# A change to a kernel

A Trainium2 kernel in Tile for eight cores. Each change is traced through the code before it is run; then its result is given, and at the end why.

## The inputs

From the reference program:

~~~python
kernel_name = 'mk_prb_d1_jaxref_r8_0e0523'
~~~

The reference program's inputs, by name, type and shape, before any split over the cores:

~~~text
L0_attn_x: bfloat16 [32, 256, 128]
L0_attn_Wq: bfloat16 [128, 128]
L0_attn_bq: bfloat16 [128]
L0_attn_Wk: bfloat16 [128, 128]
L0_attn_bk: bfloat16 [128]
L0_attn_Wv: bfloat16 [128, 128]
L0_attn_bv: bfloat16 [128]
L0_attn_Wl: bfloat16 [128, 128]
L0_attn_bl: bfloat16 [128]
L0_attn_Wo: bfloat16 [128, 128]
L0_attn_bo: bfloat16 [128]
L0_ffn_gate_w: bfloat16 [128, 8]
L0_ffn_gate_b: bfloat16 [8]
L0_ffn_w1: bfloat16 [8, 128, 512]
L0_ffn_b1: bfloat16 [8, 512]
L0_ffn_w2: bfloat16 [8, 512, 128]
L0_ffn_b2: bfloat16 [8, 128]
L0_ffn_ln_g: bfloat16 [128]
L0_ffn_ln_b: bfloat16 [128]
~~~

## The kernel

This version passes the check below.

~~~python
import numpy as np
import concourse.bass as bass
from concourse import mybir
from concourse.libnrt import PhysicalAddress, get_dma_mask_from_physical, logical_to_physical_core_id
dt = mybir.dt
AF = mybir.ActivationFunctionType
ALU = mybir.AluOpType
AX = mybir.AxisListType
BF, F32, I32 = dt.bfloat16, dt.float32, dt.int32
SHARD = ("core_a", "core_b", "hbm")
NT = 8
NB = 4
NS = 23
CSH = 40.0
def input_shard_spec():
    return {"L0_attn_x": (SHARD, None, None)}
def bc(ap, axis, shape):
    return ap.unsqueeze(axis).to_broadcast(shape)
def kernel(tc, ins, outs):
    nc = tc.nc
    out = outs[0][:, :, :]
    g = {k.replace("L0_attn_", "").replace("L0_ffn_", ""): v[tuple(slice(None) for _ in v.shape)] for k, v in ins.items()}
    from contextlib import ExitStack
    with ExitStack() as es:
        sp = es.enter_context(tc.sbuf_pool(name="sb", bufs=1))
        rot = es.enter_context(tc.sbuf_pool(name="rot", bufs=3))
        ps_s = es.enter_context(tc.psum_pool(name="ps_s", bufs=2))
        ps_al = es.enter_context(tc.psum_pool(name="ps_al", bufs=1))
        ps_g = es.enter_context(tc.psum_pool(name="ps_g", bufs=1))
        ps_y = es.enter_context(tc.psum_pool(name="ps_y", bufs=1))
        dp = es.enter_context(tc.tile_pool(name="dp", bufs=1, space=bass.MemoryType.DRAM))
        def T(shape, dtype=F32, name=None):
            return sp.tile(shape, dtype, name=name)
        nc.scalar.preload_act_table_set("natural_log_exp_and_others")
        x_sb = T([128, NT, 128], BF, "x_sb")
        xv = g["x"].rearrange("b (p h) d -> p b h d", h=2)
        x4 = x_sb[:].rearrange("p (b h) d -> p b h d", h=2)
        wk = T([128, 128], BF, "wk"); wl = T([128, 128], BF, "wl"); wq = T([128, 128], BF, "wq")
        wv = T([128, 128], BF, "wv"); wo = T([128, 128], BF, "wo"); gw = T([128, 8], BF, "gw")
        bcol = T([128, 3], BF, "bcol")
        nc.sync.dma_start(out=x4[:, 0:1], in_=xv[:, 0:1])
        nc.sync.dma_start(out=wk[:], in_=g["Wk"])
        nc.sync.dma_start(out=wl[:], in_=g["Wl"])
        nc.sync.dma_start(out=wq[:], in_=g["Wq"])
        nc.sync.dma_start(out=bcol[:, 0:1], in_=g["bq"].unsqueeze(1))
        nc.sync.dma_start(out=wv[:], in_=g["Wv"])
        nc.sync.dma_start(out=x4[:, 1:4], in_=xv[:, 1:4])
        nc.sync.dma_start(out=gw[:], in_=g["gate_w"])
        gbb = T([128, 8], BF, "gbb")
        nc.sync.dma_start(out=gbb[:], in_=g["gate_b"].partition_broadcast(128))
        w1 = T([128, 8, 512], BF, "w1"); w1r = T([128, 8, 512], BF, "w1r"); w2 = T([128, 8, 4, 128], BF, "w2")
        nc.sync.dma_start(out=w1[:], in_=g["w1"].rearrange("e d f -> d e f"))
        nc.sync.dma_start(out=w1r[:], in_=g["w1"][:, 127, :].partition_broadcast(128))
        nc.sync.dma_start(out=bcol[:, 1:2], in_=g["bv"].unsqueeze(1))
        nc.sync.dma_start(out=bcol[:, 2:3], in_=g["bl"].unsqueeze(1))
        nc.sync.dma_start(out=wo[:], in_=g["Wo"])
        crow = T([1, 3, 128], BF, "crow")
        for i, n in enumerate(("bo", "ln_b", "ln_g")):
            nc.sync.dma_start(out=crow[:, i, :], in_=g[n].unsqueeze(0))
        b2p = T([128, 8, 128], BF, "b2p")
        nc.vector.memset(b2p[:], 0.0)
        nc.sync.dma_start(out=b2p[0:1], in_=g["b2"].unsqueeze(0))
        xs = dp.tile([NT * 128, 128], BF, name="xs")
        def load_w2():
            nc.sync.dma_start(out=w2[:], in_=g["w2"].rearrange("e (c f) d -> f e c d", f=128))
        ident_np = np.eye(128, dtype=np.float32)
        ident = T([128, 128], BF, "ident")
        iop = T([128, 128], F32, "iop")
        nc.gpsimd.iota(iop[:], [[1, 128]], base=0, channel_multiplier=-1, allow_small_or_imprecise_dtypes=True)
        nc.vector.tensor_scalar(ident[:], iop[:], 0.0, None, op0=ALU.is_equal)
        utri = T([128, 128], BF, "utri")
        nc.vector.tensor_scalar(utri[:], iop[:], 0.0, None, op0=ALU.is_gt)
        ones = T([128, 128], BF, "ones")
        nc.vector.memset(ones[:], 1.0)
        iota8 = T([128, 8], F32, "iota8")
        nc.gpsimd.iota(iota8[:], [[1, 8]], base=0, channel_multiplier=0, allow_small_or_imprecise_dtypes=True)
        pcol = T([128, 1], I32, "pcol")
        nc.gpsimd.iota(pcol[:], [[0, 1]], base=0, channel_multiplier=1)
        pc2 = T([128, 1], I32, "pc2")
        nc.vector.tensor_scalar(pc2[:], pcol[:], 3, 3, op0=ALU.logical_shift_right, op1=ALU.bitwise_and)
        pc2f = T([128, 1], F32, "pc2f")
        nc.vector.tensor_copy(pc2f[:], pc2[:])
        msk = T([128, 4], F32, "msk"); mskb = T([128, 4], BF, "mskb")
        nc.vector.tensor_scalar(msk[:], iota8[:, 0:4], pc2f[:], None, op0=ALU.is_equal)
        nc.vector.tensor_scalar(mskb[:], iota8[:, 0:4], pc2f[:], None, op0=ALU.is_equal)
        pcolf = T([128, 1], F32, "pcolf")
        nc.vector.tensor_copy(pcolf[:], pcol[:])
        st = T([128, NT, 6], F32, "st"); mv = T([128, NT, 2], F32, "mv")
        lnv = T([128, NT], F32, "lnv"); rstd = T([128, NT], F32, "rstd")
        epsc = T([128, 1], F32, "epsc")
        nc.vector.memset(epsc[:], 1e-5)
        xn = T([128, NT, 128], BF, "xn")
        xnT = T([128, NT * 128], BF, "xnT")
        xT = T([128, NT * 128], BF, "xT")
        def stats(t0, t1):
            for t in range(t0, t1):
                nc.vector.bn_stats(st[:, t, :], x_sb[:, t, :])
            for t in range(t0, t1):
                nc.vector.bn_aggr(mv[:, t, :], st[:, t, :])
        def ln_rstd(t0, t1):
            nc.scalar.activation(lnv[:, t0:t1], mv[:, t0:t1, 1], AF.Ln, bias=epsc[:])
            nc.scalar.activation(rstd[:, t0:t1], lnv[:, t0:t1], AF.Exp, scale=-0.5)
        def ln_x(eng, t0, t1):
            for t in range(t0, t1):
                eng.tensor_scalar(xn[:, t, :], x_sb[:, t, :], mv[:, t, 0:1], rstd[:, t:t + 1],
                                  op0=ALU.subtract, op1=ALU.mult)
        def ln_t(t0, t1):
            p = ps_y.tile([128, t1 - t0, 128], BF, name="ptr", tag="y0")
            for t in range(t0, t1):
                nc.tensor.transpose(p[:, t - t0, :], xn[:, t, :], ident[:])
            nc.vector.tensor_copy(xnT[:, t0 * 128:t1 * 128], p[:].rearrange("p a b -> p (a b)"))
        wT = T([128, 2, 128], BF, "wT")
        wkl = T([128, 2, 128], BF, "wkl")
        bqc = T([128, 1], F32, "bqc")
        bvb = T([128, 128], BF, "bvb")
        def wprep():
            p = ps_g.tile([128, 2, 128], BF, name="pw", tag="g")
            nc.tensor.transpose(p[:, 0, :], wk[:], ident[:])
            nc.scalar.copy(wT[:, 0, :], p[:, 0, :])
            nc.vector.tensor_copy(bqc[:], bcol[:, 0:1])
            p2 = ps_al.tile([128, 256], F32, name="pw2", tag="al")
            nc.tensor.matmul(p2[:, 0:128], lhsT=wT[:, 0, :], rhs=wl[:], start=True, stop=True)
            nc.scalar.copy(wkl[:, 0, :], p2[:, 0:128])
        def wprep_v():
            p = ps_g.tile([128, 2, 128], BF, name="pwv", tag="g")
            nc.tensor.transpose(p[:, 1, :], wv[:], ident[:])
            nc.scalar.copy(wT[:, 1, :], p[:, 1, :])
            p2 = ps_al.tile([128, 256], F32, name="pwv2", tag="al")
            nc.tensor.matmul(p2[:, 128:256], lhsT=wT[:, 1, :], rhs=wl[:], start=True, stop=True)
            nc.scalar.copy(wkl[:, 1, :], p2[:, 128:256])
        qT = T([128, NT * 128], BF, "qT")
        kT = T([128, NT * 128], BF, "kT")
        kz = T([128, 4, NT * 128], BF, "kz")
        vx = T([128, NT, 16, 9], BF, "vx")
        nc.gpsimd.memset(vx[:, :, :, 8:9], 1.0)
        def proj_qk(b):
            s, e = b * 256, b * 256 + 256
            p = ps_y.tile([128, 512], F32, name="pk", tag="y1")
            p2 = p
            if b == 0:
                p2 = ps_y.tile([128, 512], F32, name="pq", tag="y0")
            nc.tensor.matmul(p[:, 0:256], lhsT=wkl[:, 0, :], rhs=xnT[:, s:e], start=True, stop=True)
            nc.tensor.matmul(p2[:, 256:512], lhsT=wq[:], rhs=xnT[:, s:e], start=True, stop=True)
            if b == 0:
                nc.scalar.activation(qT[:, s:e], p2[:, 256:512], AF.Identity, bias=bqc[:])
                nc.vector.tensor_scalar(kz[:, 0, s:e], p[:, 0:256], msk[:, 0:1], None, op0=ALU.mult)
                nc.scalar.copy(kT[:, s:e], p[:, 0:256])
                for i in range(1, 4):
                    nc.vector.tensor_scalar(kz[:, i, s:e], kT[:, s:e], msk[:, i:i + 1], None, op0=ALU.mult)
            else:
                nc.vector.tensor_copy(kT[:, s:e], p[:, 0:256])
                nc.vector.tensor_scalar(qT[:, s:e], p[:, 256:512], bqc[:], None, op0=ALU.add)
                for i in range(4):
                    nc.vector.tensor_scalar(kz[:, i, s:e], kT[:, s:e], msk[:, i:i + 1], None, op0=ALU.mult)
        def proj_v(b):
            pv = ps_y.tile([128, 512], F32, name="pv", tag="y1")
            for h in range(2):
                t = 2 * b + h
                nc.tensor.matmul(pv[:, h * 128:h * 128 + 128], lhsT=xnT[:, t * 128:t * 128 + 128],
                                 rhs=wkl[:, 1, :], start=True, stop=True)
            nc.vector.tensor_copy(vx[:, 2 * b:2 * b + 2, :, 0:8].rearrange("p t h d -> p (t h) d"),
                                  pv[:, 0:256].rearrange("p (a d) -> p a d", d=8))
        attnT = T([128, NB, 256], BF, "attnT")
        scale = 1.0 / np.sqrt(8.0)
        cshc = T([128, 1], F32, "cshc")
        nc.vector.memset(cshc[:], -CSH)
        def qk(b, u):
            jp, i = u // 4, u % 4
            s_ps = ps_s.tile([128, 2, 512], F32, name="s_ps", tag="s")
            for kb in range(2):
                for jj in range(2):
                    j = 2 * jp + jj
                    nc.tensor.matmul(s_ps[:, jj, kb * 256:kb * 256 + 256],
                                     lhsT=kz[32 * j:32 * j + 32, i, b * 256 + kb * 128:b * 256 + kb * 128 + 128],
                                     rhs=qT[32 * j:32 * j + 32, b * 256:b * 256 + 256], start=True, stop=True)
            P = rot.tile([128, 2, 512], BF, name="P", tag="P")
            nc.scalar.activation(P[:].rearrange("p a b -> p (a b)"), s_ps[:].rearrange("p a b -> p (a b)"),
                                 AF.Exp, scale=scale, bias=cshc[:])
            return P
        def av(b, u, P, o_ps):
            jp, i = u // 4, u % 4
            for jj in range(2):
                h = 4 * (2 * jp + jj) + i
                for qh in range(2):
                    for kb in range(2):
                        nc.tensor.matmul(o_ps[:, qh, h, :], lhsT=P[:, jj, kb * 256 + qh * 128:kb * 256 + qh * 128 + 128],
                                         rhs=vx[:, 2 * b + kb, h, :], start=(kb == 0), stop=(kb == 1))
        o_sb = T([128, NB, 2, 128], BF, "o_sb")
        def norm(b, o_ps):
            r = rot.tile([128, 2, 16], F32, name="rcp", tag="rcp")
            nc.vector.reciprocal(r[:], o_ps[:, :, :, 8])
            nc.vector.tensor_tensor(o_sb[:, b].rearrange("p t (h d) -> p (t h) d", d=8),
                                    o_ps[:, :, :, 0:8].rearrange("p t h d -> p (t h) d"),
                                    bc(r[:].rearrange("p t h -> p (t h)"), 2, [128, 32, 8]), op=ALU.mult)
        def norm_t(b):
            pt = ps_g.tile([128, 2, 128], BF, name="pot", tag="g")
            for h in range(2):
                nc.tensor.transpose(pt[:, h, :], o_sb[:, b, h, :], ident[:])
            nc.vector.tensor_copy(attnT[:, b, :], pt[:].rearrange("p a b -> p (a b)"))
        class Attn:
            def __init__(self, b, u):
                self.b, self.u = b, u
            def produce(self):
                self.P = qk(self.b, self.u)
            def consume(self):
                if self.u == 0:
                    als[self.b] = ps_al.tile([128, 2, 16, 9], F32, name="al", tag="al")
                av(self.b, self.u, self.P, als[self.b])
                if self.u == 7:
                    norm(self.b, als[self.b])
        als = {}
        iotaC = T([128, 8], F32, "iotaC")
        nc.gpsimd.iota(iotaC[:], [[128, 8]], base=0, channel_multiplier=0, allow_small_or_imprecise_dtypes=True)
        L8 = T([128, 8, 8], F32, "L8")
        nc.vector.tensor_tensor(L8[:], bc(iota8[:], 2, [128, 8, 8]), bc(iota8[:], 1, [128, 8, 8]), op=ALU.is_ge)
        iot23 = T([1, NS], F32, "iot23")
        nc.gpsimd.iota(iot23[:], [[1, NS]], base=0, channel_multiplier=0, allow_small_or_imprecise_dtypes=True)
        stok = T([128, NS], F32, "stok"); sprob = T([128, NS], F32, "sprob"); stok_i = T([128, NS], I32, "stok_i")
        xsl = T([128, NS, 128], BF, "xsl")
        iof = T([128, 128], F32, "iof")
        nc.gpsimd.iota(iof[:], [[1, 128]], base=0, channel_multiplier=0, allow_small_or_imprecise_dtypes=True)
        iob = T([128, 128], BF, "iob")
        nc.vector.tensor_copy(iob[:], iof[:])
        t128 = T([128, 16], F32, "t128")
        nc.gpsimd.iota(t128[:], [[0, 2], [128, NT]], base=0, channel_multiplier=0, allow_small_or_imprecise_dtypes=True)
        eid_i = T([1, NS], I32, "eid_i")
        prob = T([128, 2, NT], F32, "prob")
        S3 = [128, NT, 8]
        S4 = [128, 2, NT, 8]
        S8 = [128, 8, 8]
        R = {}
        def xt_t():
            p = ps_y.tile([128, NT, 128], BF, name="ptr2", tag="y0")
            for t in range(NT):
                nc.tensor.transpose(p[:, t, :], x_sb[:, t, :], ident[:])
            nc.vector.tensor_copy(xT[:], p[:].rearrange("p a b -> p (a b)"))
        def route_gate():
            pg = R["pg"] = ps_y.tile([128, 512], F32, name="pg", tag="y1")
            for t in range(NT):
                nc.tensor.matmul(pg[:, t * 8:t * 8 + 8], lhsT=xT[:, t * 128:t * 128 + 128], rhs=gw[:], start=True, stop=True)
            nc.tensor.matmul(pg[:, 64:72], lhsT=ones[:], rhs=gw[:], start=True, stop=True)
        cs = T([128, 8], F32, "cs"); lg = T(S3, F32, "lg"); lg2 = T(S3, F32, "lg2"); lg3 = T(S3, F32, "lg3"); lg4 = T(S3, F32, "lg4")
        mx = T(S3, F32, "mx"); mi = T(S3, dt.uint32, "mi"); mif = T([128, 2, NT], F32, "mif")
        oh = T(S4, F32, "oh"); cum = T(S3, BF, "cum"); dv = T([128, NT], F32, "dv"); ex = T([128, NT], F32, "ex")
        ex1 = T([128, NT], F32, "ex1")
        def route_top():
            pg = R["pg"]
            nc.vector.tensor_copy(cs[:], pg[:, 64:72])
            nc.vector.tensor_tensor(lg[:], bc(mv[:, :, 0], 2, S3), bc(cs[:], 1, S3), op=ALU.mult)
            nc.vector.tensor_tensor(lg2[:], pg[:, 0:64].rearrange("p (t e) -> p t e", e=8), lg[:], op=ALU.subtract)
            nc.vector.tensor_tensor(lg3[:], lg2[:], bc(rstd[:], 2, S3), op=ALU.mult)
            nc.vector.tensor_tensor(lg4[:], lg3[:], bc(gbb[:], 1, S3), op=ALU.add)
            for t in range(NT):
                nc.vector.max(mx[:, t, :], lg4[:, t, :])
            for t in range(NT):
                nc.vector.max_index(mi[:, t, :], mx[:, t, :], lg4[:, t, :])
            nc.vector.tensor_tensor(dv[:], mx[:, :, 1], mx[:, :, 0], op=ALU.subtract)
            nc.vector.tensor_copy(mif[:], mi[:].rearrange("p t k -> p k t")[:, 0:2, :])
            nc.scalar.activation(ex[:], dv[:], AF.Exp, scale=1.0 / 0.9)
            nc.vector.tensor_tensor(oh[:].rearrange("p k t e -> p (k t) e"),
                                    bc(mif[:].rearrange("p k t -> p (k t)"), 2, [128, 16, 8]),
                                    bc(iota8[:], 1, [128, 16, 8]), op=ALU.is_equal)
            nc.vector.tensor_tensor(cum[:], oh[:, 0], oh[:, 1], op=ALU.add)
        def route_count():
            c2 = cum[:].rearrange("p t e -> p (t e)")
            pn = R["pn"] = ps_g.tile([128, 512], F32, name="pn", tag="g")
            for t in range(NT):
                nc.tensor.matmul(pn[:, 0:8], lhsT=ones[:], rhs=cum[:, t, :], start=(t == 0), stop=(t == NT - 1))
            pp = R["pp"] = ps_y.tile([128, 512], F32, name="pp", tag="y1")
            nc.tensor.matmul(pp[:, 0:64], lhsT=utri[:], rhs=c2, start=True, stop=False)
            for t in range(1, NT):
                nc.tensor.matmul(pp[:, 8 * t:64], lhsT=ones[:], rhs=c2[:, 0:64 - 8 * t], start=False, stop=(t == NT - 1))
        nn = T([128, 8], F32, "nn"); ccm = T(S8, F32, "ccm"); ct = T([128, 8], F32, "ct"); cl = T(S8, F32, "cl")
        en = T([128, 8], F32, "en"); sbt = T([128, 8], F32, "sbt"); pos = T(S3, F32, "pos"); po = T(S4, F32, "po")
        sl = T([128, 16], F32, "sl"); sl_i = T([128, 16], I32, "sl_i"); lt = T([128, 2, 16], I32, "lt"); ltf = T([128, 2, 16], F32, "ltf")
        ohl = T([128, 16, 128], BF, "ohl"); oht = T([128, 16, NS], BF, "oht"); rr = T([128, 16, 3, NS], BF, "rr")
        ee = T([1, NS, 8], F32, "ee"); ef = T([1, NS], F32, "ef")
        def route_slot():
            pn, pp = R["pn"], R["pp"]
            nc.vector.tensor_copy(nn[:], pn[:, 0:8])
            nc.vector.tensor_tensor(ccm[:], bc(nn[:], 2, S8), bc(iotaC[:], 1, S8), op=ALU.is_gt)
            nc.vector.tensor_reduce(ct[:], ccm[:], AX.X, ALU.add)
            nc.vector.tensor_tensor(cl[:], bc(ct[:], 1, S8), L8[:], op=ALU.mult)
            nc.vector.tensor_reduce(en[:], cl[:], AX.X, ALU.add)
            nc.vector.tensor_tensor(sbt[:], en[:], ct[:], op=ALU.subtract)
            nc.vector.scalar_tensor_tensor(pos[:], bc(sbt[:], 1, S3), 128.0, pp[:, 0:64].rearrange("p (t e) -> p t e", e=8),
                                           op0=ALU.mult, op1=ALU.add)
            nc.vector.tensor_tensor(po[:], oh[:], bc(pos[:], 1, S4), op=ALU.mult)
            nc.vector.tensor_reduce(sl[:], po[:].rearrange("p k t e -> p (k t) e"), AX.X, ALU.add)
            nc.vector.tensor_copy(sl_i[:], sl[:])
            nc.vector.tensor_scalar(lt[:, 0, :], sl_i[:], 127, None, op0=ALU.bitwise_and)
            nc.vector.tensor_scalar(lt[:, 1, :], sl_i[:], 7, None, op0=ALU.logical_shift_right)
            nc.vector.tensor_scalar(ex1[:], ex[:], 1.0, None, op0=ALU.add)
            nc.vector.tensor_copy(ltf[:], lt[:])
            nc.vector.reciprocal(prob[:, 0, :], ex1[:])
            nc.vector.tensor_tensor(oht[:], bc(ltf[:, 1, :], 2, [128, 16, NS]), bc(iof[:, 0:NS], 1, [128, 16, NS]), op=ALU.is_equal)
            nc.vector.tensor_tensor(prob[:, 1, :], prob[:, 0, :], ex[:], op=ALU.mult)
            nc.vector.tensor_scalar(rr[:, :, 0, :], oht[:], pcolf[:], None, op0=ALU.mult)
            nc.vector.tensor_tensor(rr[:, :, 1, :], oht[:], bc(t128[:], 2, [128, 16, NS]), op=ALU.mult)
            nc.vector.tensor_tensor(rr[:, :, 2, :], oht[:], bc(prob[:].rearrange("p k t -> p (k t)"), 2, [128, 16, NS]), op=ALU.mult)
            for kt in range(16):
                nc.vector.tensor_scalar(ohl[:, kt, :], iob[:], ltf[:, 0, kt:kt + 1], None, op0=ALU.is_equal)
        tlo = T([128, NS], F32, "tlo")
        def route_list():
            pz = R["pz"] = ps_y.tile([128, 3, NS], F32, name="pz", tag="y1")
            for kt in range(16):
                nc.tensor.matmul(pz[:].rearrange("p a n -> p (a n)"), lhsT=ohl[:, kt, :], rhs=rr[:, kt].rearrange("p a n -> p (a n)"),
                                 start=(kt == 0), stop=(kt == 15))
            nc.vector.tensor_copy(tlo[:], pz[:, 0, :])
            nc.vector.tensor_tensor(stok_i[:], tlo[:], pz[:, 1, :], op=ALU.add)
            for i in range(NS):
                nc.gpsimd.indirect_dma_start(xsl[:, i, :], None, xs[:], bass.IndirectOffsetOnAxis(stok_i[:, i:i + 1], 0))
            nc.vector.tensor_copy(stok[:], stok_i[:])
            nc.vector.tensor_copy(sprob[:], pz[:, 2, :])
            nc.vector.tensor_tensor(ee[:], bc(iot23[:], 2, [1, NS, 8]), bc(en[0:1, :], 1, [1, NS, 8]), op=ALU.is_ge)
            nc.vector.tensor_reduce(ef[:], ee[:], AX.X, ALU.add)
            nc.vector.tensor_scalar(eid_i[:], ef[:], 7.0, None, op0=ALU.min)
        w1f = T([128, 8, 512], BF, "w1f")
        w1v = w1f[:].rearrange("p e f -> p (e f)")
        w2f = w2[:].rearrange("p e c d -> p (e c d)")
        b2f = b2p[:].rearrange("p e d -> p (e d)")
        xgT = T([128, NS, 128], BF, "xgT")
        nc.gpsimd.memset(xgT[96:128], 1.0)
        hT = T([128, NS, 512], BF, "hT")
        ye = T([128, NS, 128], BF, "ye")
        iot_t = T([128, 1024], dt.float16, "iot_t")
        nc.gpsimd.iota(iot_t[:], [[1, 1024]], base=0, channel_multiplier=0, allow_small_or_imprecise_dtypes=True)
        def w1prep(a, z):
            for e in range(a, z):
                nc.vector.tensor_tensor(w1f[:, e, :], w1[:, e, :], w1r[:, e, :], op=ALU.subtract)
        def w1bias():
            nc.sync.dma_start(out=w1f[127:128, :, :], in_=g["b1"].unsqueeze(0))
        def gather(a, z):
            p = ps_g.tile([128, 4, 128], BF, name="pxg", tag="g")
            for i in range(a, z):
                nc.tensor.transpose(p[:, i - a, :], xsl[:, i, :], ident[:])
            nc.vector.tensor_copy(xgT[0:127, a:z, :], p[0:127, 0:z - a, :])
        class Ffn:
            def __init__(self, a, z):
                self.a, self.z = a, z
            def produce(self):
                a, z = self.a, self.z
                h_ps = ps_s.tile([128, 2, 512], F32, name="h_ps", tag="s")
                for i in range(a, z):
                    v = nc.tensor.value_load(eid_i[0:1, i:i + 1], min_val=0, max_val=7)
                    for c in range(4):
                        nc.tensor.matmul(h_ps[:, i - a, c * 128:c * 128 + 128], lhsT=w1v[:, bass.ds(v * 512 + c * 128, 128)],
                                         rhs=xgT[:, i, :], start=True, stop=True)
                nc.scalar.activation(hT[:, a:z, :].rearrange("p a b -> p (a b)"), h_ps[:, 0:z - a].rearrange("p a b -> p (a b)"), AF.Gelu)
            def consume(self):
                down(self.a, self.z)
        def down(a, z):
            ye_ps = ps_g.tile([128, 4, 128], F32, name="ye_ps", tag="g")
            for i in range(a, z):
                v = nc.tensor.value_load(eid_i[0:1, i:i + 1], min_val=0, max_val=7)
                for c in range(4):
                    nc.tensor.matmul(ye_ps[:, i - a, :], lhsT=hT[:, i, c * 128:c * 128 + 128],
                                     rhs=w2f[:, bass.ds(v * 512 + c * 128, 128)], start=(c == 0), stop=False)
                nc.tensor.matmul(ye_ps[:, i - a, :], lhsT=ones[:], rhs=b2f[:, bass.ds(v * 128, 128)], start=False, stop=True)
            nc.vector.tensor_copy(ye[:, a:z, :], ye_ps[:, 0:z - a, :])
        def combine(i, yy):
            cm = rot.tile([128, 1024], BF, name="cm", tag="cm")
            nc.vector.tensor_scalar(cm[:], iot_t[:], stok[:, i:i + 1], sprob[:, i:i + 1], op0=ALU.is_equal, op1=ALU.mult)
            for t in range(NT):
                nc.tensor.matmul(yy[t // 4][:, t % 4, :], lhsT=cm[:, t * 128:t * 128 + 128], rhs=ye[:, i, :],
                                 start=(i == 0 and t % 4 == 0), stop=(i == NS - 1), skip_group_check=True)
        zz = T([128, NT, 128], F32, "zz")
        gB = T([128, 128], F32, "gB"); cB = T([128, 128], F32, "cB")
        xc = T([128, NT, 128], F32, "xc")
        def consts():
            p0 = ps_g.tile([128, 8], F32, name="pbv", tag="g")
            nc.tensor.matmul(p0[:, 0:1], lhsT=wl[:], rhs=bcol[:, 1:2], start=True, stop=True)
            blf = T([128, 1], F32, "blf"); bvlc = T([128, 1], F32, "bvlc")
            nc.vector.tensor_copy(blf[:], bcol[:, 2:3])
            nc.vector.tensor_scalar(bvlc[:], p0[:, 0:1], blf[:], None, op0=ALU.add)
            nc.vector.tensor_scalar(bvb[:], ones[:], bvlc[:], None, op0=ALU.mult)
            p = ps_g.tile([128, 512], F32, name="pc", tag="g")
            nc.tensor.matmul(p[:, 0:128], lhsT=ones[0:1, :], rhs=crow[0:1, 2, :], start=True, stop=True)
            nc.tensor.matmul(p[:, 128:256], lhsT=bvb[:], rhs=wo[:], start=True, stop=False)
            nc.tensor.matmul(p[:, 128:256], lhsT=ones[0:1, :], rhs=crow[0:1, 0, :], start=False, stop=False)
            nc.tensor.matmul(p[:, 128:256], lhsT=ones[0:1, :], rhs=crow[0:1, 1, :], start=False, stop=True)
            nc.vector.tensor_copy(gB[:], p[:, 0:128])
            nc.vector.tensor_copy(cB[:], p[:, 128:256])
            nc.gpsimd.tensor_tensor(xc[:], x_sb[:], bc(cB[:], 1, [128, NT, 128]), op=ALU.add)
        st2 = T([128, NT, 6], F32, "st2"); mv2 = T([128, NT, 2], F32, "mv2")
        lv = T([128, NT], F32, "lv2"); rs = T([128, NT], F32, "rs2")
        zn = T([128, NT, 128], F32, "zn")
        def ffn_ln(yy):
            for t in range(NT):
                nc.vector.bn_stats(st2[:, t, :], yy[t // 4][:, t % 4, :])
                nc.vector.bn_aggr(mv2[:, t, :], st2[:, t, :])
            nc.scalar.activation(lv[:], mv2[:, :, 1], AF.Ln, bias=epsc[:])
            nc.scalar.activation(rs[:], lv[:], AF.Exp, scale=-0.5)
            for t in range(NT):
                nc.vector.tensor_scalar(zn[:, t, :], yy[t // 4][:, t % 4, :], mv2[:, t, 0:1], rs[:, t:t + 1],
                                        op0=ALU.subtract, op1=ALU.mult)
                if t % 2:
                    s2 = slice(t - 1, t + 1)
                    nc.gpsimd.tensor_tensor(zn[:, s2, :], zn[:, s2, :], bc(gB[:], 1, [128, 2, 128]), op=ALU.mult)
                    nc.gpsimd.tensor_tensor(zz[:, s2, :], zn[:, s2, :], xc[:, s2, :], op=ALU.add)
        mine = [T([128, 256], BF, f"mine{b}") for b in range(NB)]
        every = [T([128, 7, 256], BF, f"every{b}") for b in range(NB)]
        for b in range(NB):
            nc.vector.memset(every[b][:], 0.0)
        ov = out.rearrange("(r b) (p h) d -> b p r (h d)", b=NB, h=2)
        def final(b, cc):
            p = ps_g.tile([128, 512], F32, name="po", tag="g")
            for h in range(2):
                nc.tensor.matmul(p[:, h * 128:h * 128 + 128], lhsT=attnT[:, b, h * 128:h * 128 + 128], rhs=wo[:], start=True, stop=True)
            nc.vector.tensor_tensor(mine[b][:], p[:, 0:256], zz[:, 2 * b:2 * b + 2, :].rearrange("p a d -> p (a d)"), op=ALU.add)
            for arm in tc.SwitchCoreId([mybir.EngineType.Pool], n=128):
                lg = arm.logical
                rank = lg % 8
                phys = [logical_to_physical_core_id(lg - rank + r, arm.node_id_4, trn_type="TRN2") for r in range(8)]
                masks = [get_dma_mask_from_physical(phys[r], phys[0]) for r in range(8)]
                if rank == 0:
                    if b == 0:
                        cc.wait_entry_barrier(synchronizes=[e[:] for e in every])
                    cc.wait_inc(cc.sems[b], sum(bin(m).count("1") for m in masks[1:]), acquire=[every[b][:]])
                else:
                    pa = PhysicalAddress.from_phys(phys[0])
                    cc.remote_dma(every[b][:, rank - 1, :], mine[b][:], remote_sem=cc.sems[b], pid=pa.pnc,
                                  routing_id=pa.rid, dma_engine_mask=masks[rank])
            nc.sync.dma_start(out=ov[b][:, 0, :], in_=mine[b][:])
            nc.sync.dma_start(out=ov[b][:, 1:8, :], in_=every[b][:])
        def store_xs():
            nc.sync.dma_start(out=xs[:].rearrange("(t p) r -> p t r", p=128), in_=xn[:])
        yy = []
        def open_y():
            yy.append(ps_y.tile([128, 4, 128], F32, name="y0", tag="y0"))
            yy.append(ps_y.tile([128, 4, 128], F32, name="y1", tag="y1"))
        def comb(i):
            if not yy:
                open_y()
            combine(i, yy)
        EXPSET = "natural_log_exp_and_others"
        ffn_at = list(range(0, NS, 2))
        NA = 4
        jobs = [Attn(b, u) for b in range(2) for u in range(8)]
        jobs += [Ffn(a, min(a + 2, NS)) for a in ffn_at[:NA]]
        jobs += [Attn(2, u) for u in range(8)]
        jobs += [Ffn(a, min(a + 2, NS)) for a in ffn_at[NA:]]
        jobs += [Attn(3, u) for u in range(8)]
        nj = len(jobs)
        nA, n2, nB, n3 = 16, 16 + NA, 24 + NA, 24 + len(ffn_at)
        fill = {n: [] for n in range(nj)}
        def at(n, f, *a):
            fill[n].append((f, a))
        at(0, stats, 2, 8)
        at(0, xt_t)
        at(0, ln_rstd, 2, 8)
        at(0, route_gate)
        at(0, ln_x, nc.gpsimd, 4, 8)
        at(1, route_top)
        at(1, ln_x, nc.vector, 2, 4)
        at(1, store_xs)
        at(2, route_count)
        at(2, ln_t, 2, 4)
        at(3, proj_qk, 1)
        at(3, route_slot)
        at(4, proj_v, 1)
        at(5, load_w2)
        at(6, route_list)
        at(8, norm_t, 0)
        for q in range(4):
            at(8 + q, w1prep, 2 * q, 2 * q + 2)
        at(11, w1bias)
        at(11, ln_t, 4, 8)
        at(12, proj_qk, 2)
        at(12, proj_v, 2)
        at(13, proj_qk, 3)
        at(13, proj_v, 3)
        at(13, gather, 0, 4)
        at(15, consts)
        at(15, gather, 4, 8)
        at(17, norm_t, 1)
        at(n2, gather, 8, 12)
        at(n2 + 3, gather, 12, 16)
        at(n2 + 6, gather, 16, 20)
        at(nB, gather, 20, 23)
        for k in range(2 * NA):
            at(n2 + k, comb, k)
        at(nB + 1, norm_t, 2)
        at(nB, comb, 8) if False else None
        k = 2 * NA
        for n in range(n3, nj):
            for _ in range(2):
                if k < NS:
                    at(n, comb, k)
                    k += 1
        stats(0, 2)
        ln_rstd(0, 2)
        wprep()
        ln_x(nc.vector, 0, 2)
        ln_t(0, 2)
        proj_qk(0)
        def prod(n):
            if n in (nA, nB):
                nc.scalar.preload_act_table_set("gelu_and_others")
            if n in (n2, n3):
                nc.scalar.preload_act_table_set(EXPSET)
            jobs[n].produce()
        prod(0)
        wprep_v()
        prod(1)
        proj_v(0)
        with tc.collective(replica_groups=[list(range(8))], shared_outs=[e[:] for e in every], sems=NB) as cc:
            for n in range(nj):
                if n + 2 < nj:
                    prod(n + 2)
                jobs[n].consume()
                for f, a in fill[n]:
                    f(*a)
            while k < NS:
                comb(k)
                k += 1
            ffn_ln(yy)
            norm_t(3)
            for b in range(4):
                final(b, cc)
~~~

## The check

Each version is built for the chip and then run in the instruction-level simulator with its race detector on. The run must end, and the outputs must be finite and agree with the reference within bounds. A version can fail by a data race, a semaphore race, a deadlock, NaN or inf, wrong values, a read of memory that it has not written, or a refusal by the build. The simulator fills memory that was never written with NaN and refuses most reads of bytes that still belong to an earlier tile. Tile gives a tile its slot at its first write; tiles of one tag take their slots in the order in which the code first writes them, while other ready work may be reordered; a deadlock over slots is found when the kernel is built.

## Change 1, to the kernel above

~~~diff
--- before.py
+++ after.py
@@ -488,33 +488,35 @@
                 if k < NS:
                     at(n, comb, k)
                     k += 1
-        stats(0, 2)
-        ln_rstd(0, 2)
-        wprep()
-        ln_x(nc.vector, 0, 2)
-        ln_t(0, 2)
-        proj_qk(0)
-        def prod(n):
-            if n in (nA, nB):
-                nc.scalar.preload_act_table_set("gelu_and_others")
-            if n in (n2, n3):
-                nc.scalar.preload_act_table_set(EXPSET)
-            jobs[n].produce()
-        prod(0)
-        wprep_v()
-        prod(1)
-        proj_v(0)
-        with tc.collective(replica_groups=[list(range(8))], shared_outs=[e[:] for e in every], sems=NB) as cc:
-            for n in range(nj):
-                if n + 2 < nj:
-                    prod(n + 2)
-                jobs[n].consume()
-                for f, a in fill[n]:
-                    f(*a)
-            while k < NS:
-                comb(k)
-                k += 1
-            ffn_ln(yy)
-            norm_t(3)
-            for b in range(4):
-                final(b, cc)
+        E = mybir.EngineType
+        with tc.manual_schedule(engines={E.PE, E.Activation, E.DVE, E.Pool}):
+            stats(0, 2)
+            ln_rstd(0, 2)
+            wprep()
+            ln_x(nc.vector, 0, 2)
+            ln_t(0, 2)
+            proj_qk(0)
+            def prod(n):
+                if n in (nA, nB):
+                    nc.scalar.preload_act_table_set("gelu_and_others")
+                if n in (n2, n3):
+                    nc.scalar.preload_act_table_set(EXPSET)
+                jobs[n].produce()
+            prod(0)
+            wprep_v()
+            prod(1)
+            proj_v(0)
+            with tc.collective(replica_groups=[list(range(8))], shared_outs=[e[:] for e in every], sems=NB) as cc:
+                for n in range(nj):
+                    if n + 2 < nj:
+                        prod(n + 2)
+                    jobs[n].consume()
+                    for f, a in fill[n]:
+                        f(*a)
+                while k < NS:
+                    comb(k)
+                    k += 1
+                ffn_ln(yy)
+                norm_t(3)
+                for b in range(4):
+                    final(b, cc)
~~~

### Trace

1. The diff has one hunk. It adds `E = mybir.EngineType`, opens `with tc.manual_schedule(engines={E.PE, E.Activation, E.DVE, E.Pool}):`, and indents the whole driver under it: the prologue from `stats(0, 2)` to `proj_v(0)`, the collective block, the job loop, the `comb` tail, `ffn_ln`, `norm_t(3)` and `final`. No shape, tag, index, semaphore or operand changes. The four engines named are TensorE, ScalarE, VectorE and GpSimd; SP is not named. Setup before the block (loads, iotas, memsets) stays outside.

2. Names first. `E` is assigned before use and nothing printed reads another `E`. `prod` is still defined before `prod(0)`, `k` is still the count left by the `for n in range(n3, nj)` loop, and `cc` still encloses every `final`. Nothing is read under a new name.

3. What the new context means. Its body is not printed. Its name and argument say that, on the four listed engines, the instructions are issued in the order in which the code writes them, not in the scheduler's priority order. The question then is whether the written order is executable for each engine. Dependencies on data always point backwards in the text, so they cannot form a cycle. Slot waits can: a tile's first write waits for release of the slot's former tile, and that release depends on all of the former tile's accessors, including ones written later. Every single-slot tag needs a check that the last reader of a tile is written before the first write of the next one.

4. Tag `s`, two slots. `qk` writes `s_ps` and the `AF.Exp` activation reads it inside the same call. `Ffn.produce` does the same with `h_ps`. Every tile's last reader is in its own `produce`, so this tag closes.

5. Tag `P`, three slots. The prologue writes P0 and P1. Trip n=0 writes P2, then consumes P0. Trip n=1 writes P3 into the slot of P0, whose `av` matmuls are already written. A middle trip, n=6, writes P8 after job 5 has been consumed. The last Attn produce, in trip nj-3, follows the same pattern. It closes. `rcp` and `cm` are used up within one call each.

6. Tag `al`, one slot. `pw2` is copied in `wprep`, `pwv2` in `wprep_v`. `als[0]` opens in `consume` at n=0, and `norm` reads it at n=7. `als[1]` opens at n=8 and ends at n=15. `als[2]` and `als[3]` each open after the preceding `norm`. The written order is executable.

7. Tag `g`, one slot. `pw` and `pwv` are read in their own calls. `pn` is written in `route_count` at n=2 and read by `nc.vector.tensor_copy(nn[:], pn[:, 0:8])` in `route_slot` at n=3. Does anything of tag `g` come between? `ln_t(2, 4)` uses `y0`, `proj_qk(1)` uses `y1`, and `qk`/`av` use `s` and `al`. The next is `norm_t(0)` at n=8. It closes. Later `gather`, `down`, `consts`, `norm_t` and `final` evacuate each tile before the next opens.

8. Tag `y0`, one slot: `ptr`, `pq`, `ptr2` in `xt_t`, `ptr` again at n=2 and n=11, then `y0` of `open_y`. Each is evacuated in its own call before the next is written, so nothing is held across calls.

9. Tag `y1`, one slot, by hand. `proj_qk(0)` writes `pk` and reads it. `proj_v(0)` writes `pv` and reads it. At n=0 `route_gate` writes `pg`; at n=1 `route_top` reads it. At n=2 `route_count` writes `pp`: `pp = R["pp"] = ps_y.tile([128, 512], F32, name="pp", tag="y1")`. Its only reader is `nc.vector.scalar_tensor_tensor(pos[:], ..., pp[:, 0:64]...)`, in `route_slot`.
 The list for n=3 is built by `at(3, proj_qk, 1)` and then `at(3, route_slot)`, and `for f, a in fill[n]` runs them in that order. So `proj_qk(1)` asks for `y1` while `pp` still has an unread result.

10. Following that at n=3. In `proj_qk(1)`, `p = ps_y.tile([128, 512], F32, name="pk", tag="y1")` gets its slot at the first matmul into `p[:, 0:256]`. On TensorE that matmul waits for release of `pp`, hence for the `pos` instruction on VectorE. On VectorE, `proj_qk(1)` takes the `else` arm: `nc.vector.tensor_copy(kT[:, s:e], p[:, 0:256])` is written before anything of `route_slot`. That copy needs the matmul's result. The Trainium skill's PSUM page says the VectorE queue is strict FIFO, so once the copy is at the head, `pos` cannot pass it.
 The cycle: matmul into `pk` → release of `pp` → `pos` → behind `tensor_copy(kT...)` on VectorE → matmul into `pk`.

11. Can anything break this cycle? The tag has `bufs=1`, so there is no second slot. `pos` is on VectorE, which is in the engine set. No second reader of `pp` can free it early. Before the change the scheduler was free to put `route_slot`'s ready VectorE work ahead of the copy, while `pk` still came after `pp` in the tag's order; fixing VectorE's order takes that freedom away.

12. Remaining `y1` places: `proj_v(1)` at n=4, `pz` in `route_list` at n=6, `proj_qk` and `proj_v` at n=12 and n=13, and the accumulator `y1` from `comb` at n2=20. Each earlier tile is read before the next is written. Only n=3 is inverted.

13. GpSimd order: `ln_x` tiles 4 to 7 at n=0, the gathers of `route_list` at n=6, `xc` at n=15, then `ffn_ln` and the remote sends. `store_xs` at n=1 follows all `ln_x` writes, so the gathers' source is written earlier in the text. No second cycle appears here.

14. Weighing. No changed operand, shape or semaphore can give wrong values, a race or an illegal instruction. The one fault is the inverted `y1` order at n=3, which is certain if the context pins VectorE to written order; that reading rests on its name and arguments, as its body is not shown. A cycle over slots is found at the build. The forecast is a deadlock between TensorE's first matmul of `proj_qk(1)` and VectorE's read of `pp` in `route_slot`.

Verdict before the run: it deadlocks (chance of passing: 5 in 100).

### Result

The version deadlocked.

~~~text
concourse.bass_interp.DeadlockException: Deadlock detected!
Tile pk_478 (needed by I-479, InstMatmult from kernel.py::142) is waiting for a slot of tag 'y1' of pool 'ps_y' (bufs=1); all of that tag's slots are held by pp_450.
If the tiles on a line above must be live at the same time, raise bufs= for their tag or give some of them another tag.
Core 0, ins I-480, InstMatmult from kernel.py::143 deadlocked waiting for instruction I-479, InstMatmult from kernel.py::142 to start in instruction I-480
Core 0, ins I-481, InstTensorCopy from kernel.py::151 deadlocked waiting for instruction I-479, InstMatmult from kernel.py::142 to complete in instruction I-481
Core 0, ins I-481, InstTensorCopy from kernel.py::151 deadlocked waiting for instruction I-480, InstMatmult from kernel.py::143 to complete in instruction I-481
Core 0, ins I-482, InstTensorScalarPtr from kernel.py::152 deadlocked waiting for instruction I-480, InstMatmult from kernel.py::143 to complete in instruction I-482
Core 0, ins I-482, InstTensorScalarPtr from kernel.py::152 deadlocked waiting for instruction I-481, InstTensorCopy from kernel.py::151 to start in instruction I-482
Core 0, ins I-483, InstTensorScalarPtr from kernel.py::154 deadlocked waiting for instruction I-481, InstTensorCopy from kernel.py::151 to complete in instruction I-483
Core 0, ins I-483, InstTensorScalarPtr from kernel.py::154 deadlocked waiting for instruction I-482, InstTensorScalarPtr from kernel.py::152 to start in instruction I-483
Core 0, ins I-484, InstTensorScalarPtr from kernel.py::154 deadlocked waiting for instruction I-481, InstTensorCopy from kernel.py::151 to complete in instruction I-484
Core 0, ins I-484, InstTensorScalarPtr from kernel.py::154 deadlocked waiting for instruction I-483, InstTensorScalarPtr from kernel.py::154 to start in instruction I-484
Core 0, ins I-485, InstTensorScalarPtr from kernel.py::154 de
~~~

## Trying a fix

Steps 9 and 10 found this fault. `pk_478` is `proj_qk(1)`'s tile, I-479 its first matmul, I-481 the `tensor_copy` into `kT`, and `pp_450` the holder of `y1`. `route_slot`, which frees `pp`, must precede `proj_qk(1)`; swapping the two entries keeps the whole manual schedule.

~~~diff
--- before.py
+++ after.py
@@ -457,6 +457,6 @@
         at(2, route_count)
         at(2, ln_t, 2, 4)
+        at(3, route_slot)
         at(3, proj_qk, 1)
-        at(3, route_slot)
         at(4, proj_v, 1)
         at(5, load_w2)
~~~

`pos` now precedes the `kT` copy on VectorE and waits only for matmuls of n=2, so `pp` is freed before `pk` needs `y1`. `proj_qk(1)` stays in n=3, ahead of its first use by `prod(8)` at n=6, and `proj_v(1)` at n=4 finds `pk` read. Space and counts are unchanged. Every other one-slot tag is read before it is reopened. The remaining risk is the core switch on GpSimd inside the manual schedule, which the deadlock may have hidden. Chance of passing: 90 in 100.

The patched version passed the check.

The run confirms that the swap cures the deadlock with the whole schedule kept; the patched version was not run on a chip. It gives up `proj_qk(1)`'s VectorE work going ahead of `route_slot`'s. No other place needs mending. "must precede" is too strong: with `pp` in tag `y1`, only `pos` and what it waits for have to come before the `kT` copy. "waits only for matmuls of n=2" leaves out `sbt`, made on VectorE earlier in `route_slot`. The core switch caused no failure.

## Why change 1 failed

The deciding rule, from the code and the message: with written order fixed, a single-slot tile's last reader must not stand, on its engine, behind the tag's next first write or an instruction that needs that write. That the context pins written order is read from its name and the message's waits "to start". Before the change the scheduler could move `route_slot` work ahead of the copy.

On a chip. The build stops while the instructions are being ordered, so no program exists and nothing reaches a chip.

The trace in hindsight. Steps 9 and 10 decided it: they name the tiles, the tag and the VectorE copy, and the order of the n=3 fill, which is in the code and not in the message. Step 8 is false in one point: the `y0` of `open_y` is not evacuated in its own call but is held from n=20 to `ffn_ln`; this does no harm, because no later tile of that tag follows it. Steps 3 and 11 rested on a guess about the unprinted body of `tc.manual_schedule`; the message bears them out. Step 12's claim, that only n=3 is inverted on `y1`, fits the patched version, which passed with only the two n=3 entries swapped. No second fault showed.

To carry over. When a change fixes an engine's issue order to the written order, walk each tag through the code, slot by slot, and check that no use of a tile, and nothing that this use waits for, stands on its engine behind the first write of the next tile in that slot or behind an instruction that needs that write. A reader written later in the text than that first write, but on another engine, is harmless unless it needs that write itself, or that write or an instruction that needs it stands ahead of the reader or of something that the reader waits for.
